# A change to a kernel

A Trainium2 kernel in Tile. Each change is traced through the code before it is run; then its result is given, and at the end why.

## The inputs

The reference program's inputs, by name, type and shape:

~~~text
L0_attn_x: float32 [8, 512, 128]
L0_attn_wq1: float32 [64, 64]
L0_attn_bq1: float32 [64]
L0_attn_wk1: float32 [64, 64]
L0_attn_bk1: float32 [64]
L0_attn_wv1: float32 [64, 64]
L0_attn_bv1: float32 [64]
L0_attn_wo1: float32 [64, 64]
L0_attn_bo1: float32 [64]
L0_attn_wq2: float32 [64, 64]
L0_attn_bq2: float32 [64]
L0_attn_wk2: float32 [64, 64]
L0_attn_bk2: float32 [64]
L0_attn_wv2: float32 [64, 64]
L0_attn_bv2: float32 [64]
L0_attn_wo2: float32 [64, 64]
L0_attn_bo2: float32 [64]
L0_attn_g1: float32 [64]
L0_attn_be1: float32 [64]
L0_attn_g2: float32 [64]
L0_attn_be2: float32 [64]
L0_attn_w_ff1: float32 [512, 128]
L0_attn_b_ff1: float32 [512]
L0_attn_w_ff2: float32 [128, 512]
L0_attn_b_ff2: float32 [128]
L0_attn_g_ff: float32 [128]
L0_attn_be_ff: float32 [128]
L0_ffn_Wg: float32 [128, 16]
L0_ffn_w1: float32 [16, 128, 512]
L0_ffn_w2: float32 [16, 512, 128]
L1_attn_Wq: float32 [128, 128]
L1_attn_Wk: float32 [128, 128]
L1_attn_Wv: float32 [128, 128]
L1_attn_Wo: float32 [128, 128]
L1_ffn_gate_w: float32 [8, 128]
L1_ffn_gate_b: float32 [8]
L1_ffn_w0: float32 [8, 256, 128]
L1_ffn_b0: float32 [8, 256]
L1_ffn_w1: float32 [8, 256, 128]
L1_ffn_b1: float32 [8, 256]
L1_ffn_w2: float32 [8, 128, 256]
L1_ffn_b2: float32 [8, 128]
~~~

## The kernel

This version passes the check below. Parts that the changes do not touch are left out, as marked.

~~~python
from contextlib import ExitStack, nullcontext
import ml_dtypes
import numpy as np
import concourse.bass as bass
import concourse.tile as tile
from concourse import mybir
from concourse.masks import make_identity
from concourse._compat import with_exitstack
F32 = mybir.dt.float32
BF16 = mybir.dt.bfloat16
I32 = mybir.dt.int32
AF = mybir.ActivationFunctionType
ALU = mybir.AluOpType
AX = mybir.AxisListType
PSUM = bass.MemoryType.PSUM
DRAM = bass.MemoryType.DRAM
P = 128
B, S, D = 8, 512, 128
T = B * S
NT = T // P
TB = S // P
DH = 64
DK = 8
NH = 16
EPS = 1e-5
DFF = 512
E0, F0 = 16, 512
CAP = T // E0
E1, H1 = 8, 256
NEG = -1.0e30
MAGIC = float(0x5F3759DF)
BLK = 256
NB = 2 * T // BLK + E1 - 1
RS = T + BLK
XW = D + 1
NSLOT = E1 * RS + E1 * BLK
PK = 3 * H1 + 4 + D
NTERM = 6
KSC = 61
LEAD = 12
LAG = 2
NQUAD = 16 * 16
_ROWS = [("bv", D), ("bo", D), ("g12", D), ("be12", D), ("bff2", D), ("gff", D), ("beff", D), ("gate_b", E1)]
_ROW_AT = {}
for _name, _n in _ROWS:
    _ROW_AT[_name] = (sum(n for _, n in _ROWS[: len(_ROW_AT)]), _n)
NROW = sum(n for _, n in _ROWS)
@with_exitstack
def recurrent_moe_kernel(ctx: ExitStack, tc: tile.TileContext, a: dict, out: bass.AP):
    nc = tc.nc
    pool = lambda name, bufs, **kw: ctx.enter_context(tc.tile_pool(name=name, bufs=bufs, **kw))
    const = pool("const", 1)
    work = pool("work", 2)
    dram = pool("dram", 1, space=DRAM)
    dram2 = pool("dram2", 2, space=DRAM)
    p_s1 = pool("p_s1", 2, space=PSUM)
    p_s2 = pool("p_s2", 3, space=PSUM)
    p_av = pool("p_av", 1, space=PSUM)
    p_pj = pool("p_pj", 2, space=PSUM)
    def bank(shape, name):
        return p_pj.tile(shape, F32, tag="pj", name=name)
    def wt(shape, name, dt=F32, tag=None, bufs=2):
        return work.tile(shape, dt, tag=tag or name, name=name, bufs=bufs)
    def ct(shape, name, dt=F32):
        return const.tile(shape, dt, name=name)
    x = ct([P, NT, D], "x")
    for b in range(B):
        nc.sync.dma_start(
            out=x[:, b * TB : (b + 1) * TB, :],
            in_=a["x"][b * S : (b + 1) * S, :].rearrange("(n p) d -> p n d", p=P),
        )
    ident = ct([P, P], "ident")
    make_identity(nc, ident)
    def load(name, shape, dt=F32):
        t = ct(shape, name, dt)
        nc.scalar.dma_start(out=t, in_=a[name])
        return t
    holt = wt([P, TB, S], "hTf", bufs=1)[:, 0:2, :].rearrange("p a b -> p (a b)")[:, 0 : S + (TB - 1) * P]
    nc.scalar.dma_start(out=holt, in_=a["holt"])
    wqkvo = [load("wqkvo0", [P, 4, P])]
    bqk = load("bqk0", [P, 2])
    wg = load("Wg", [P, E0])
    rows = ct([P, NROW], "rows")
    nc.scalar.dma_start(out=rows, in_=a["rows"].partition_broadcast(P))
    def row(name, n=TB):
        at, width = _ROW_AT[name]
        return rows[:, at : at + width].unsqueeze(1).to_broadcast([P, n, width])
    stk = []
    for i in range(2):
        q = ct([P, 8, S], f"qst{i}", BF16)
        k = ct([P, 8, S], f"kst{i}", BF16)
        stk.append((q, k))
    wqkvo.append(load("wqkvo1", [P, 4, P]))
# ... lines 94 to 98 left out
    for i in range(2):
        v = ct([P, TB, 2, 8, 32], f"vbuf{i}")
        nc.gpsimd.memset(v, 0.0)
        for c in range(2):
            nc.gpsimd.memset(v[:, :, c, :, 16 + c : 17 + c], 1.0)
        vbuf.append(v)
    before = ct([P, P], "before")
    nc.gpsimd.memset(before, 1.0)
    nc.gpsimd.affine_select(
        out=before, in_=before, pattern=[[1, P]], compare_op=ALU.is_gt, fill=0.0, base=0, channel_multiplier=-1
    )
    ones = ct([P, P], "ones")
    nc.gpsimd.memset(ones, 1.0)
    dmask = ct([P, S], "dmask")
    nc.gpsimd.memset(dmask, 0.0)
    nc.gpsimd.affine_select(
        out=dmask[:, S - P : S], in_=dmask[:, S - P : S], pattern=[[-1, P]], compare_op=ALU.is_ge, fill=NEG,
        base=0, channel_multiplier=1,
    )
    z = ct([P, NT, D], "z")
    xn = ct([P, NT, D], "xn")
    gw = ct([P, NT], "gw")
    gidx = ct([P, NT], "gidx", I32)
    w01 = ct([P, 2, NT], "w01")
    msb = [ct([P, 64], f"msb{i}") for i in range(2)]
    slots = dram.tile([2 * T, D], F32, name="slots")
    eout = dram.tile([T, D], F32, name="eout")
    slots1 = dram.tile([NSLOT, XW], F32, name="slots1")
    acc1 = dram.tile([2 * T + 2 * E1 * BLK, D], F32, name="acc1")
    scatters = {"slots": [], "slots1": [], "acc1": []}
    def scattered(name, ins):
        tc.declare_no_dep(ins.ins, group=name, reason="distinct rows")
        tc.add_to_no_dep_group(name, ins.ins)
        scatters[name].append(ins.ins)
    def behind(name, ins):
        for i in scatters[name]:
            tc.add_manual_dep(
                ins.ins, i.name, mybir.DependencyInfo(mybir.DependencyClass.Sync, mybir.DependencyReason.DATA)
            )
    first_e, last_e = 10.0, 82.0
    first_b, last_b = 16 * B + 40.0, 248.0
    def tiles(b):
        return slice(b * TB, (b + 1) * TB)
    def stats_of(srcs, name, into):
        n = len(srcs)
        mv = wt([P, n, 2], f"mv_{name}", bufs=4)
        for k, src in enumerate(srcs):
            st = wt([P, 6], "bnst", bufs=4)
            nc.vector.bn_stats(st, src)
            nc.vector.bn_aggr(mv[:, k, :], st)
            if k % 2 and k + 1 < n:
                yield
        v, y, t = (wt([P, n], f"n{c}_{name}", bufs=4 if c == "y" else 2) for c in "vyt")
        nc.gpsimd.tensor_scalar_add(v, mv[:, :, 1], EPS)
        nc.gpsimd.tensor_scalar(y.bitcast(I32), v.bitcast(I32), -0.5, MAGIC, ALU.mult, ALU.add)
        for _ in range(3):
            nc.gpsimd.tensor_mul(t, y, y)
            nc.gpsimd.tensor_mul(t, t, v)
            nc.gpsimd.tensor_scalar(t, t, -0.5, 1.5, ALU.mult, ALU.add)
            nc.gpsimd.tensor_mul(y, y, t)
        into[name] = mv, y
    def normalized(dsts, srcs, stats, eng):
        mv, rs = stats
        for k, (dst, src) in enumerate(zip(dsts, srcs)):
            eng.tensor_scalar(dst, src, mv[:, k, 0:1], rs[:, k : k + 1], ALU.subtract, ALU.mult)
            yield
    def transposes(src, name):
        pt = bank([P, S], f"pt_{name}")
        for i in range(TB):
            nc.tensor.transpose(pt[:, i * P : (i + 1) * P], src[:, i, :], ident)
        return pt
    chains, running, done = [], [], set()
    def chain(*steps):
        chains.append(list(steps))
    def spread(steps, start, end):
        n = len(steps)
        steps = [(start + (end - start) * (i + 0.5) / n, fn) for i, fn in enumerate(steps) if fn is not None]
        chain(*((t, *fn) if isinstance(fn, tuple) else (t, fn, True) for t, fn in steps))
    def light(fn):
        return (fn, False)
    def advance(entry):
        try:
            next(entry[0])
        except StopIteration:
            entry[1].pop(0)
            return False
        return True
    def start(c):
        g = c[0][1]()
        if g is None:
            c.pop(0)
            return
        entry = (g, c)
        if advance(entry):
            running.append(entry)
    def gap(time):
        running[:] = [e for e in running if advance(e)]
        heavy = 0
        while True:
            busy = [e[1] for e in running]
            ready = [c for c in chains if c and c[0][0] <= time and not any(c is x for x in busy)]
            ready = [c for c in ready if not c[0][2] or heavy == 0 or (heavy == 1 and c[0][0] < time - 1.0)]
            if not ready:
                return
            c = min(ready, key=lambda c: c[0][0])
            heavy += c[0][2]
            start(c)
    zTs, stks = {}, {}
    def prep(s):
        layer, b = divmod(s, B)
        w = wqkvo[layer]
        def inputs():
            if layer == 0:
                pt = transposes(z[:, tiles(b), :], "z")
                zT = wt([P, S], "zT")
                nc.scalar.copy(zT, pt)
            else:
                zT = z[:, tiles(b), :].rearrange("p n d -> p (n d)")
            zTs[s] = zT
            stks[s] = dram2.tile([2, NTERM, P, S], BF16, tag="stk", name="stk")
        def side(j):
# ... lines 220 to 238 left out
            d = stks[s][j]
            terms = [(0, 3, 0), (3, 2, 1), (5, 1, 2)] if j == 0 else [(0, -3, 0), (3, -2, 0), (5, -1, 0)]
            for first, n, part in terms:
                dst = d[first : first + abs(n)].rearrange("r o t -> o r t")
                if n > 0:
                    src = pc[:, part : part + 1, :].to_broadcast([P, n, S])
                else:
                    src = pc[:, 0:-n, :]
                nc.sync.dma_start(out=dst, in_=src)
        def stacks():
            for j in range(2):
                t = stk[s % 2][j]
                src = stks[s][j].rearrange("r (d h p) t -> h (r d) p t", d=DK, h=2)
                for h in range(2):
                    nc.sync.dma_start(out=t[64 * h : 64 * h + NTERM * DK], in_=src[h])
                    if b < 2:
                        nc.scalar.dma_start(
                            out=t[64 * h + NTERM * DK : 64 * h + 64], in_=a["ext"][layer, j, h]
                        )
            done.add(("stacks", s))
        def values():
            pv = bank([P, TB, 2, 8, DK], "pv")
# ... lines 261 to 265 left out
            for c in range(2):
                dst = vbuf[s % 2][:, :, c, :, c * DK : (c + 1) * DK]
                if layer == 0:
                    bias = row("bv").rearrange("p i (c t d) -> p i c t d", c=2, t=8)[:, :, c]
                    nc.vector.tensor_tensor(dst, pv[:, :, c], bias, ALU.add)
                else:
                    nc.vector.tensor_copy(dst, pv[:, :, c])
            if layer == 0:
                nc.gpsimd.tensor_add(z[:, tiles(b), :], z[:, tiles(b), :], row("bo"))
            done.add(("values", s))
        t = 16 * (s - 1)
        if s == 0:
            return [inputs, lambda: side(0), lambda: side(1), stacks, values]
        t0, t1, t2 = (-LEAD + 1.0, -LEAD + 3.0, -LEAD + 5.0) if s == 1 else (t - 7.0, t - 5.0, t - 3.0)
        chain(
            (t0, inputs, True), (t1, lambda: side(0), True), (t2, lambda: side(1), True),
            (t + 0.1, stacks, False), (t + LAG + 0.6, values, True),
        )
    def head(u, c, t):
        half, tt = divmod(t, 2)
        return half, 4 * u + 2 * tt + c
    def score1(s, u, qt, c, t):
        q, k = stk[s % 2]
        half, hp = head(u, c, t)
        assert ("stacks", s) in done
        w = (qt + 1) * P if s >= B else S
        r = slice(64 * half, 64 * half + KSC)
        ps = p_s1.tile([P, S], F32, tag="s1", name="s1")
        nc.tensor.matmul(ps[:, 0:w], q[r, hp, qt * P : (qt + 1) * P], k[r, hp, 0:w], start=True, stop=True)
        col = 32 * u + t * 8 + c * 4 + qt
        dst = msb[s % 2][:, col : col + 1]
        if s < B:
            nc.vector.tensor_reduce(out=dst, in_=ps, axis=AX.X, op=ALU.max)
        else:
            junk = wt([P, S], "junk", BF16, bufs=1)
            nc.vector.tensor_tensor_reduce(
                out=junk[:, 0:w], in0=ps[:, 0:w], in1=dmask[:, S - w : S], scale=1.0, scalar=-3.0e38,
                op0=ALU.add, op1=ALU.max, accum_out=dst,
            )
    def flush(s, u):
# ... lines 306 to 316 left out
        d = dram2.tile([3, 32, P], BF16, tag="mxd", name="mxd")
        nc.sync.dma_start(out=d.rearrange("c r t -> r c t"), in_=mp)
        for h in range(2):
            nc.sync.dma_start(
                out=q[64 * h + KSC : 64 * h + 64, 4 * u : 4 * u + 4, :],
                in_=d[:, 16 * h : 16 * h + 16, :].rearrange("c (p n) t -> c p (n t)", p=4),
            )
        done.add(("flush", s, u))
    escale = float(DK**-0.5)
    avs, ets, ons = {}, {}, {}
    def score2(s, u, kt, c, t):
        q, k = stk[s % 2]
        half, hp = head(u, c, t)
        assert ("flush", s, u) in done
        q0 = kt * P if s >= B else 0
        w = S - q0
        r = slice(64 * half, 64 * half + 64)
        if t == 0:
            ets[s, u, kt, c] = wt([P, 4, S], "et", bufs=3)
        ps = p_s2.tile([P, S], F32, tag="s2", name="s2")
        nc.tensor.matmul(ps[:, 0:w], k[r, hp, kt * P : (kt + 1) * P], q[r, hp, q0:S], start=True, stop=True)
        et = ets[s, u, kt, c]
        nc.scalar.activation(et[:, t, 0:w], ps[:, 0:w], AF.Exp, scale=escale)
        if t == 3 and s >= B:
            nc.gpsimd.affine_select(
                out=et[:, :, 0:P], in_=et[:, :, 0:P], pattern=[[0, 4], [1, P]], compare_op=ALU.is_ge, fill=0.0,
                base=0, channel_multiplier=-1,
            )
    def weigh(s, u, kt, c):
        assert ("values", s) in done
        q0 = kt * P if s >= B else 0
        w = S - q0
        if kt == 0 and c == 0:
            avs[s, u] = p_av.tile([P, S], F32, tag="av", name="av")
        av = avs[s, u]
        et = ets.pop((s, u, kt, c))
        for t in range(4):
            nc.tensor.matmul(
                av[32 * t : 32 * t + 32, q0:S], vbuf[s % 2][:, kt, c, 4 * u + t, :], et[:, t, 0:w],
                start=(kt == 0 and c == 0), stop=(kt == TB - 1 and c == 1),
            )
    ots = {}
    def gathered(s, u):
        ot = wt([P, S], "ot")
        nc.scalar.copy(ot, avs.pop((s, u)))
        ots[s, u] = ot
    def outputs(s, u):
        ot = ots.pop((s, u))
        po = bank([P, TB, 4, 32], "po")
        for i in range(TB):
            nc.tensor.transpose(po[:, i].rearrange("p t e -> p (t e)"), ot[:, i * P : (i + 1) * P], ident)
        rc = wt([P, TB, 4, 2], "rc")
        nc.vector.reciprocal(rc, po[:, :, :, 16:18])
        if u == 0:
            ons[s] = wt([P, TB, D], "on")
        on = ons[s]
        for c in range(2):
            dst = on[:, :, 64 * u : 64 * u + 64].rearrange("p i (t c d) -> p i t c d", t=4, c=2)[:, :, :, c]
            nc.vector.tensor_tensor(
                dst, po[:, :, :, c * DK : (c + 1) * DK],
                rc[:, :, :, c : c + 1].to_broadcast([P, TB, 4, DK]), ALU.mult,
            )
    onTs = {}
    def out_turned(s):
        pt = transposes(ons.pop(s), "on")
        onT = wt([P, S], "onT", tag="yT", bufs=1)
        nc.scalar.copy(onT, pt)
        onTs[s] = onT
    def projected(s):
        onT = onTs.pop(s)
        pr = bank([P, TB, D], "pr")
        for i in range(TB):
            nc.tensor.matmul(
                pr[:, i, :], onT[:, i * P : (i + 1) * P], wqkvo[s // B][:, 3, :], start=True, stop=True
            )
        return pr
    def tail_a(b):
        st = {}
        yb = z[:, tiles(b), :]
        def residual():
            pr = projected(b)
            nc.vector.tensor_tensor(yb, pr, yb, ALU.add)
        halves = [z[:, b * TB + i, m * DH : (m + 1) * DH] for i in range(TB) for m in range(2)]
        wholes = [z[:, b * TB + i, :] for i in range(TB)]
        def stats12():
            yield from stats_of(halves, "12", st)
        def norms():
            yield from normalized(halves, halves, st["12"], nc.gpsimd)
            nc.gpsimd.tensor_mul(yb, yb, row("g12"))
            yield
            nc.gpsimd.tensor_add(yb, yb, row("be12"))
        def turned():
            pt = transposes(yb, "y")
            st["yT"] = wt([P, S], "yT", bufs=1)
            nc.scalar.copy(st["yT"], pt)
            st["hT"] = wt([P, TB, S], "hTf", bufs=1)
            nc.gpsimd.tensor_add(yb, yb, row("bff2"))
        def hidden(c):
            ph = bank([P, S], "ph_f")
            nc.tensor.matmul(ph, wff1[:, c * P : (c + 1) * P], st["yT"], start=True, stop=True)
            nc.scalar.activation(st["hT"][:, c, :], ph, AF.Relu, bias=bff1[:, c : c + 1], scale=1.0)
        def back(i):
            po = bank([P, D], "po_f")
            for c in range(DFF // P):
                nc.tensor.matmul(
                    po, st["hT"][:, c, i * P : (i + 1) * P], wff2[:, c, :], start=(c == 0), stop=(c == DFF // P - 1)
                )
            nc.vector.tensor_tensor(yb[:, i, :], po, yb[:, i, :], ALU.add)
        def stats():
            yield from stats_of(wholes, "f", st)
        def norm():
            yield from normalized(wholes, wholes, st["f"], nc.gpsimd)
            nc.gpsimd.tensor_mul(yb, yb, row("gff"))
            yield
            nc.gpsimd.tensor_add(yb, yb, row("beff"))
            done.add(("tail", b))
        t = 16 * (b + 1) + LAG + 1.0
        steps = [(t + 0.4, lambda: out_turned(b), True), (t + 1.0, residual, True), (t + 1.4, stats12, False)]
        steps += [(t + 4.0, norms, False), (t + 7.0, turned, True)]
        steps += [(t + 7.6 + 0.5 * c, lambda c=c: hidden(c), True) for c in range(DFF // P)]
        steps += [(t + 9.8 + 0.5 * i, lambda i=i: back(i), True) for i in range(TB)]
        chain(*steps, (t + 11.8, stats, False), (t + 14.0, norm, False))
    run1 = ct([P, E1], "run1")
    nc.gpsimd.memset(run1, 0.0)
    rev1 = ct([P, TB, E1], "rev1")
    nc.gpsimd.iota(
        rev1, pattern=[[0, TB], [-1, E1]], base=E1, channel_multiplier=0, allow_small_or_imprecise_dtypes=True
    )
    base1 = ct([P, TB, E1], "base1")
    nc.gpsimd.iota(
        base1, pattern=[[0, TB], [RS, E1]], base=0, channel_multiplier=0, allow_small_or_imprecise_dtypes=True
    )
    def tail_b(b):
        st = {}
        yb, xb = z[:, tiles(b), :], x[:, tiles(b), :]
        def fetch():
            assert ("tail", b) in done and ("experts",) in done
            gm = wt([P, TB, D], "gm")
            for i in range(TB):
                j = b * TB + i
                nc.gpsimd.indirect_dma_start(
                    out=gm[:, i, :], out_offset=None, in_=eout,
                    in_offset=bass.IndirectOffsetOnAxis(ap=gidx[:, j : j + 1], axis=0),
                )
                yield
            st["gm"] = gm
        def gates():
            gm = st["gm"]
            th = wt([P, TB, D], "th", bufs=1)
            for i in range(TB):
                nc.scalar.activation(th[:, i, :], gm[:, i, :], AF.Tanh, scale=gw[:, b * TB + i : b * TB + i + 1])
            st["th"] = th
        def combine():
            gm, th = st["gm"], st["th"]
            nc.vector.scalar_tensor_tensor(gm, th, 1.0, gm, ALU.add, ALU.mult)
            yield
            for i in range(TB):
                j = b * TB + i
                nc.vector.scalar_tensor_tensor(gm[:, i, :], gm[:, i, :], gw[:, j : j + 1], z[:, j, :], ALU.mult, ALU.mult)
                if i % 2:
                    yield
            nc.vector.tensor_add(xb, xb, gm)
        def stats():
            xs = wt([P, 2, TB, XW], "xs", bufs=1)
            nc.gpsimd.iota(
                xs.bitcast(I32)[:, :, :, D], pattern=[[T, 2], [P, TB]], base=b * S, channel_multiplier=1
            )
            st["xs"] = xs
            yield from stats_of([x[:, b * TB + i, :] for i in range(TB)], "f", st)
        def norm():
            xs = st["xs"]
            for h in range(2):
                i = slice(2 * h, 2 * h + 2)
                mv, rs = st["f"]
                for i in (2 * h, 2 * h + 1):
                    nc.vector.tensor_scalar(
                        xs[:, 0, i, 0:D], x[:, b * TB + i, :], mv[:, i, 0:1], rs[:, i : i + 1], ALU.subtract, ALU.mult
                    )
                yield
            nc.scalar.copy(xs[:, 1, :, 0:D], xs[:, 0, :, 0:D])
        def turned():
            pt = bank([P, S], "pt_x1")
            for i in range(TB):
                nc.tensor.transpose(pt[:, i * P : (i + 1) * P], st["xs"][:, 0, i, 0:D], ident)
            nc.scalar.copy(yb.rearrange("p n d -> p (n d)"), pt)
            done.add(("input", b))
        def logits():
            pl = bank([P, TB, E1], "pl1")
# ... lines 505 to 512 left out
            for n in range(2):
                oh = hot[:, n]
                wide = lambda t: t.unsqueeze(2).to_broadcast([P, TB, E1])
                nc.vector.tensor_reduce(out=tops[:, n, :], in_=lg, axis=AX.X, op=ALU.max)
                nc.vector.tensor_tensor(oh, lg, wide(tops[:, n, :]), ALU.is_equal)
                yield
                nc.vector.tensor_mul(oh, oh, rev1)
                nc.vector.tensor_reduce(out=fst, in_=oh, axis=AX.X, op=ALU.max)
                yield
                nc.vector.tensor_tensor(oh, oh, wide(fst), ALU.is_equal)
# ... lines 523 to 558 left out
            nc.vector.tensor_copy(gi, go)
            st["gi"] = gi
        def send(n):
            for i in range(TB):
                k = n * TB + i
                scattered("slots1", nc.gpsimd.indirect_dma_start(
                    out=slots1, out_offset=bass.IndirectOffsetOnAxis(ap=st["gi"][:, k : k + 1], axis=0),
                    in_=st["xs"][:, n, i, :], in_offset=None,
                ))
                yield
            if n:
                done.add(("sent", b))
        t = max(last_e + 1.0 + 8.0 * b, 16 * (b + 1) + LAG + 17.0)
        chain(
            (t, fetch, False), (t + 2.5, gates, False), (t + 3.1, combine, False), (t + 4.2, stats, False),
            (t + 6.8, norm, False), (t + 7.6, turned, True), (t + 8.4, logits, True), (t + 10.4, places, True),
            (t + 12.6, lambda: send(0), False), (t + 13.6, lambda: send(1), False),
        )
    def expert(e):
        st = {}
        def loads():
            st["w1"] = wt([P, F0], "w1", tag="w1")
            nc.sync.dma_start(out=st["w1"], in_=a["w1"][e])
            st["w2"] = wt([P, F0 // P, D], "w2", tag="w2")
            nc.sync.dma_start(out=st["w2"], in_=a["w2"][e].rearrange("(c p) m -> p c m", p=P))
            st["xe"] = wt([P, CAP // P, D], "xe", tag="xe")
            behind("slots", nc.sync.dma_start(
                out=st["xe"], in_=slots[e * CAP : (e + 1) * CAP, :].rearrange("(n p) d -> p n d", p=P)
            ))
        def turned():
            pt = bank([P, CAP], "pt_xe")
            for i in range(CAP // P):
                nc.tensor.transpose(pt[:, i * P : (i + 1) * P], st["xe"][:, i, :], ident)
            st["xeT"] = wt([P, CAP], "xeT", tag="xeT")
            nc.vector.tensor_copy(st["xeT"], pt)
            st["hT"] = wt([P, F0 // P, CAP], "heT", tag="heT", bufs=1)
        def hidden(c):
            ph = bank([P, 2, CAP], "ph_e")
            for i in range(2):
                nc.tensor.matmul(
                    ph[:, i, :], st["w1"][:, (c + i) * P : (c + i + 1) * P], st["xeT"], start=True, stop=True
                )
            nc.scalar.activation(st["hT"][:, c : c + 2, :], ph, AF.Relu)
        def back(i):
            po = bank([P, D], "po_e")
            for c in range(F0 // P):
# ... lines 605 to 607 left out
            if i == 0:
                st["eo"] = wt([P, CAP // P, D], "eo", tag="eo")
            eo = st["eo"]
            nc.scalar.copy(eo[:, i, :], po)
            if i == CAP // P - 1:
                nc.sync.dma_start(
                    out=eout[e * CAP : (e + 1) * CAP, :].rearrange("(n p) d -> p n d", p=P), in_=eo
                )
                if e == E0 - 1:
                    done.add(("experts",))
        w = (last_e - first_e) / E0
        t = first_e + w * e
        chain((t - w * 0.7, loads, False))
        spread([turned, None, lambda: hidden(0), lambda: hidden(2), None, lambda: back(0), lambda: back(1)], t, t + w * 1.1)
    tab = {}
    nc.sync.dma_start(
        out=slots1[E1 * RS :, :].rearrange("(k r) d -> k (r d)", r=BLK), in_=a["pads"][E1:].rearrange("k r d -> k (r d)")
    )
    def in_turn():
        return tc.issue_after(tab["last"].ins) if "last" in tab else nullcontext()
    def table():
        f = lambda shape, name: wt(shape, name, tag=f"tb_{name}", bufs=1)
        steps = T // BLK
        thr = f([P, E1, steps], "thr")
        nc.gpsimd.iota(
            thr, pattern=[[0, E1], [BLK, steps]], base=0, channel_multiplier=0, allow_small_or_imprecise_dtypes=True
        )
        nc.vector.tensor_tensor(thr, run1.unsqueeze(2).to_broadcast([P, E1, steps]), thr, ALU.is_gt)
        nblk = f([P, E1], "nblk")
        nc.vector.tensor_reduce(out=nblk, in_=thr, axis=AX.X, op=ALU.add)
        cum = f([P, E1], "cum")
        nc.vector.tensor_copy(cum, nblk)
        for e in range(1, E1):
            nc.vector.tensor_add(cum[:, e : e + 1], cum[:, e : e + 1], cum[:, e - 1 : e])
        num = f([P, NB], "num")
        nc.gpsimd.iota(num, pattern=[[1, NB]], base=0, channel_multiplier=0, allow_small_or_imprecise_dtypes=True)
        past = f([P, NB, E1], "past")
        nc.vector.tensor_tensor(
            past, cum.unsqueeze(1).to_broadcast([P, NB, E1]), num.unsqueeze(2).to_broadcast([P, NB, E1]), ALU.is_le
        )
        res = f([P, 2 * NB + E1], "res")
        ex = f([P, NB], "ex")
        nc.vector.tensor_reduce(out=ex, in_=past, axis=AX.X, op=ALU.add)
        nc.vector.tensor_tensor(past, past, nblk.unsqueeze(1).to_broadcast([P, NB, E1]), ALU.mult)
        done = f([P, NB], "done")
        nc.vector.tensor_reduce(out=done, in_=past, axis=AX.X, op=ALU.add)
        nc.vector.tensor_sub(done, num, done)
        nc.vector.tensor_scalar(done, done, float(BLK), None, ALU.mult)
        nc.vector.scalar_tensor_tensor(res[:, 0:NB], ex, float(RS), done, ALU.mult, ALU.add)
        nc.vector.tensor_single_scalar(res[:, NB : 2 * NB], ex, float(E1 - 1), ALU.min)
        nc.vector.tensor_tensor(res[:, 2 * NB :], run1, base1[:, 0, :], ALU.add)
        ti = wt([P, 2 * NB + E1], "ti", I32, bufs=1)
        nc.vector.tensor_copy(ti, res)
        tab["t"] = ti
        for e in range(E1):
            with in_turn():
                at_row = nc.sync.value_load(ti[0:1, 2 * NB + e : 2 * NB + e + 1], min_val=0, max_val=NSLOT - BLK)
                tab["last"] = nc.sync.dma_start(out=slots1[bass.ds(at_row, BLK), :], in_=a["pads"][e])
                behind("slots1", tab["last"])
    def block(i):
        st = {}
        def loads():
            ti = tab["t"]
            st["x"] = wt([P, 2, XW], "xb", tag="xe")
            with in_turn():
                r = nc.sync.value_load(ti[0:1, i : i + 1], min_val=0, max_val=NSLOT - BLK)
                e = nc.sync.value_load(ti[0:1, NB + i : NB + i + 1], min_val=0, max_val=E1 - 1)
                st["w"] = xn[:, 16 + 8 * (i % 2) : 24 + 8 * (i % 2), :].rearrange("p n d -> p (n d)")[:, 0:PK]
                nc.sync.dma_start(
                    out=st["x"], in_=slots1[bass.ds(r, BLK), :].rearrange("(n p) d -> p n d", p=P)
                )
                tab["last"] = nc.sync.dma_start(
                    out=st["w"], in_=a["pack"][bass.ds(e, 1)].rearrange("o p k -> p (o k)")
                )
        def turned():
            pt = bank([P, BLK], "pt_xb")
            for n in range(2):
                nc.tensor.transpose(pt[:, n * P : (n + 1) * P], st["x"][:, n, 0:D], ident)
            st["xT"] = wt([P, BLK], "xbT", tag="xeT")
            nc.scalar.copy(st["xT"], pt)
            st["hb"] = wt([P, 2], "hb")
            nc.scalar.mul(st["hb"], st["w"][:, 3 * H1 + 2 : 3 * H1 + 4], 0.5)
            st["act"] = wt([P, 2, BLK], "act", tag="w1")
        def hidden(c):
            w = st["w"]
            ph = bank([P, 2, BLK], "ph_b")
            for j in (1, 0):
                nc.tensor.matmul(
                    ph[:, j, :], w[:, j * H1 + c * P : j * H1 + (c + 1) * P], st["xT"], start=True, stop=True
                )
            b0 = w[:, 3 * H1 + c : 3 * H1 + c + 1]
            b1 = w[:, 3 * H1 + 2 + c : 3 * H1 + 3 + c]
            both = wt([P, 2, BLK], "thb", tag="w2")
            th, h0 = both[:, 0], both[:, 1]
            nc.scalar.activation(th, ph[:, 1, :], AF.Tanh, bias=st["hb"][:, c : c + 1], scale=0.5)
            nc.scalar.activation(h0, ph[:, 0, :], AF.Identity, bias=b0, scale=1.0)
            yield
            nc.vector.scalar_tensor_tensor(h0, ph[:, 1, :], b1, h0, ALU.add, ALU.mult)
            nc.vector.scalar_tensor_tensor(st["act"][:, c, :], th, 1.0, h0, ALU.add, ALU.mult)
        def back():
            w2 = st["w"][:, 2 * H1 : 3 * H1].rearrange("p (c d) -> p c d", c=2)
            po = bank([P, 2, D], "po_b")
            for n in range(2):
                for c in range(2):
                    nc.tensor.matmul(
                        po[:, n, :], st["act"][:, c, n * P : (n + 1) * P], w2[:, c, :], start=(c == 0), stop=(c == 1)
                    )
            ob = wt([P, 2, D], "ob", tag="eo")
            b2 = st["w"][:, 3 * H1 + 4 :].unsqueeze(1).to_broadcast([P, 2, D])
            nc.vector.scalar_tensor_tensor(ob, po, 0.5, b2, ALU.mult, ALU.add)
            st["ob"] = ob
        def scatter():
            ob = st["ob"]
            for n in range(2):
                scattered("acc1", nc.gpsimd.indirect_dma_start(
                    out=acc1,
                    out_offset=bass.IndirectOffsetOnAxis(ap=st["x"].bitcast(I32)[:, n, D : D + 1], axis=0),
                    in_=ob[:, n, :], in_offset=None,
                ))
                yield
        w = (last_b - first_b) / NB
        t = first_b + w * i
        chain((t - 0.62 * w, loads, False))
        spread(
            [turned, None, lambda: hidden(0), lambda: hidden(1), None, None, back, None, light(scatter)], t, t + 1.35 * w
        )
    def stored1(b):
        pr = projected(B + b)
        nc.scalar.copy(z[:, tiles(b), :], pr)
        done.add(("kept", b))
    def finish(b):
        st = {}
        def loads():
            g = xn[:, 8 * (b % 2) : 8 * (b % 2) + 8, :].rearrange("p (m n) d -> p m n d", m=2)
            for n in range(2):
                r0 = n * T + b * S
                behind("acc1", nc.sync.dma_start(
                    out=g[:, n], in_=acc1[r0 : r0 + S, :].rearrange("(n p) d -> p n d", p=P)
                ))
            st["g"] = g
        def mix():
            g = st["g"]
            assert ("kept", b) in done
            for i in range(TB):
                j = b * TB + i
# ... lines 753 to 760 left out
        def close():
            g = st["g"]
            nc.vector.scalar_tensor_tensor(g[:, 0], g[:, 1], 1.0, g[:, 0], ALU.add, ALU.mult)
            nc.vector.scalar_tensor_tensor(g[:, 0], z[:, tiles(b), :], 0.5, g[:, 0], ALU.mult, ALU.mult)
            yield
            nc.vector.tensor_add(g[:, 0], g[:, 0], x[:, tiles(b), :])
            nc.sync.dma_start(
                out=out[b * S : (b + 1) * S, :].rearrange("(n p) d -> p n d", p=P), in_=g[:, 0]
            )
        t = max(16 * (B + b + 1) + LAG + 3.0, last_b + 3.0 + 1.2 * b)
        chain((t, loads, False), (t + 1.0, mix, False), (t + 1.8, close, False))
    st0 = {}
    def stats0(b):
        return stats_of([x[:, b * TB + i, :] for i in range(TB)], "f0", st0.setdefault(b, {}))
    def norm0(b):
        yield from normalized(
            [xn[:, b * TB + i, :] for i in range(TB)], [x[:, b * TB + i, :] for i in range(TB)], st0[b]["f0"],
            nc.vector,
        )
        nc.scalar.copy(z[:, tiles(b), 0:DH], xn[:, tiles(b), 0:DH])
        done.add(("norm0", b))
    def smooth(b):
        assert ("norm0", b) in done and ("norm0", b + 1) in done
        ph = bank([P, TB, 2, DH], "ph_holt")
        xv = xn.rearrange("p (b i) d -> p b i d", i=TB)
        for i in range(TB):
            for j in range(i + 1):
                w = holt[:, i * P : (i + 1) * P] if j == 0 else holt[:, S + (i - j) * P : S + (i - j + 1) * P]
                nc.tensor.matmul(
                    ph[:, i], w, xv[:, b : b + 2, j, 0:DH], start=(j == 0), stop=(j == i)
                )
        for k in range(2):
            nc.scalar.copy(z[:, tiles(b + k), DH:D], ph[:, :, k, :])
# ... lines 794 to 804 left out
    def wide(t):
        return t.unsqueeze(2).to_broadcast([P, NT, E0])
    def route_consts():
        nc.gpsimd.memset(runs, 1.0)
        nc.gpsimd.memset(runs[:, :, 0:1], 0.0)
        nc.gpsimd.iota(
            rev, pattern=[[0, NT], [-1, E0]], base=E0, channel_multiplier=0, allow_small_or_imprecise_dtypes=True
        )
    def turned0(b):
        pt = transposes(xn[:, tiles(b), :], "xn")
        st0["x", b] = wt([P, S], "r1")
        nc.scalar.copy(st0["x", b], pt)
    def logits0(b):
        xT = st0["x", b]
        pl = bank([P, TB, E0], "pl")
        for i in range(TB):
            nc.tensor.matmul(pl[:, i, :], xT[:, i * P : (i + 1) * P], wg, start=True, stop=True)
        nc.scalar.copy(lg[:, tiles(b), :], pl)
    small = {n: ct([P, NT], f"rt_{n}") for n in ("top", "gate", "first", "loc", "valid", "base", "go", "spare")}
    sidx = ct([P, NT], "sidx", I32)
    def route0():
# ... lines 826 to 833 left out
        nc.vector.tensor_mul(oh, oh, rev)
        nc.vector.tensor_reduce(out=first, in_=oh, axis=AX.X, op=ALU.max)
        nc.vector.tensor_tensor(oh, oh, wide(first), ALU.is_equal)
        nc.vector.tensor_reduce(out=gate, in_=sh, axis=AX.X, op=ALU.add)
# ... lines 838 to 846 left out
        nc.tensor.matmul(pin, before, oh, start=True, stop=True)
        nc.vector.tensor_tensor(sh, pin, incl.rearrange("p e j -> p j e"), ALU.add)
        nc.vector.tensor_mul(sh, sh, oh)
        nc.vector.tensor_reduce(out=loc, in_=sh, axis=AX.X, op=ALU.add)
        nc.vector.tensor_single_scalar(valid, loc, float(CAP), ALU.is_lt)
        nc.vector.scalar_tensor_tensor(gw, gate, 0.5, valid, ALU.mult, ALU.mult)
        nc.vector.tensor_scalar(base, first, -float(CAP), float(E0 * CAP), ALU.mult, ALU.add)
        nc.vector.tensor_add(go, base, loc)
        nc.vector.tensor_sub(go, go, spare)
        nc.vector.tensor_mul(go, go, valid)
        nc.vector.tensor_add(go, go, spare)
        nc.vector.tensor_copy(sidx, go)
        nc.vector.tensor_single_scalar(loc, loc, float(CAP - 1), ALU.min)
        nc.vector.tensor_add(loc, loc, base)
        nc.vector.tensor_copy(gidx, loc)
    def dispatch0(b):
        for j in range(b * TB, (b + 1) * TB):
            scattered("slots", nc.gpsimd.indirect_dma_start(
                out=slots, out_offset=bass.IndirectOffsetOnAxis(ap=sidx[:, j : j + 1], axis=0),
                in_=xn[:, j, :], in_offset=None,
            ))
    def straight(fn):
        for _ in fn() or ():
            pass
    for fn in [lambda: stats0(0), lambda: stats0(1), lambda: norm0(0), lambda: norm0(1), lambda: smooth(0), *prep(0)]:
        straight(fn)
    route_consts()
    for s in range(1, 2 * B):
        prep(s)
    for b in range(B):
        t = -LEAD + 0.8 * b
        steps = [(t - 1.6, lambda b=b: stats0(b), False), (t + 0.2, lambda b=b: norm0(b), False)] if b >= 2 else []
        chain(*steps, (t + 1.4, lambda b=b: turned0(b), True), (t + 2.0, lambda b=b: logits0(b), True))
        if b % 2 and b > 1:
            chain((t + 1.5, lambda b=b: smooth(b - 1), True))
    t = -LEAD + 8.2
    chain((t, route0, True), *((t + 0.5, lambda b=b: dispatch0(b), False) for b in range(B)))
    for s in range(2 * B):
        for u in range(2):
            chain((16 * s - LEAD + 8 * (u + 1) + 0.4, lambda s=s, u=u: flush(s, u), True))
            chain((16 * s + 8 * (u + 1) + LAG + 0.6, lambda s=s, u=u: outputs(s, u), True))
    for e in range(E0):
        expert(e)
    for b in range(B):
        tail_a(b)
        tail_b(b)
    chain((first_b - 3.0, table, False))
    for i in range(NB):
        block(i)
    for b in range(B):
        t = 16 * (B + b + 1) + LAG + 1.4
        chain((t, lambda b=b: out_turned(B + b), True), (t + 0.6, lambda b=b: stored1(b), True))
        finish(b)
    def parts(g):
        s, n = divmod(g, 16)
        u, n = divmod(n, 8)
        kt, c = divmod(n, 2)
        return s, u, kt, c
    E = mybir.EngineType
    ctx.enter_context(tc.manual_schedule(engines={E.PE, E.Activation, E.DVE, E.SP}))
    for g in range(-LEAD, NQUAD + LAG):
        for i, t in enumerate((0, 2, 1, 3)):
            if 0 <= g < NQUAD:
                score2(*parts(g), t)
            if g + LEAD < NQUAD:
                score1(*parts(g + LEAD), t)
            if i == 1 and LAG <= g:
                weigh(*parts(g - LAG))
                if (g - LAG) % 8 == 7:
                    gathered(*divmod((g - LAG) // 8, 2))
            gap(g + i / 4)
    g = float(NQUAD + LAG)
    while running or any(chains):
        gap(g)
        g += 0.25
def _holt_matrix():
# ... lines 923 to 928 left out
    for t in range(1, S):
# ... lines 930 to 934 left out
        m[t] = level
    return np.concatenate([m[:, 0:P].T, m[P:, P : 2 * P].T], axis=1).astype(np.float32)
def _extra_rows():
    bf = ml_dtypes.bfloat16
# ... lines 939 to 942 left out
    for h in range(NH):
# ... lines 944 to 953 left out
        for i in range(TB):
            e[1, 0, half, 6 + i, hp, i * P : i * P + P // 2] = 1.0
            e[1, 1, half, 6 + i, hp, i * P + P // 2 : (i + 1) * P] = -65536.0
    return e
def _pads():
    p = np.zeros((2 * E1, BLK, XW), np.float32)
    p[:, :, D] = np.arange(2 * T, 2 * T + 2 * E1 * BLK, dtype=np.int32).view(np.float32).reshape(2 * E1, BLK)
    return p
_ORDER = np.array(
    [[[8 * (t // 2) + 4 * u + 2 * (t % 2) + c for c in range(2)] for t in range(4)] for u in range(2)]
)
def _laid_out(z):
    def both(k):
        w = np.zeros((D, D), z["L0_attn_wq1"].dtype)
        for m in range(2):
            w[m * DH : (m + 1) * DH, m * DH : (m + 1) * DH] = z[f"L0_attn_{k}{m + 1}"].T
        return w
    def pair(k):
        return np.concatenate([z[f"L0_attn_{k}1"], z[f"L0_attn_{k}2"]])
# ... lines 973 to 975 left out
    def qkvo(q, k, v, o):
        return np.stack([q[:, by_feature], k[:, by_feature], v[:, by_place], o[by_output]], axis=1)
    def columns(v):
        return v.reshape(-1, P).T
# ... lines 980 to 1007 left out
def kernel(**inputs):
# ... lines 1009 to 1012 left out
    for name, v in _laid_out({k: np.asarray(v) for k, v in inputs.items()}).items():
        arrays[f"in_{name}_dram"] = v
        args[name] = nc.dram_tensor(
            f"in_{name}_dram", v.shape, mybir.dt.from_np(v.dtype), kind="ExternalInput"
        ).ap()
    out = nc.dram_tensor("out_dram", (T, D), F32, kind="ExternalOutput").ap()
# ... lines 1019 to 1023 left out
~~~

## The check

Each version is built for the chip and then run in the instruction-level simulator with its race detector on. The run must end, and the outputs must be finite and agree with the reference within bounds. A version can fail by a data race, a semaphore race, a deadlock, NaN or inf, wrong values, a read of memory that it has not written, or a refusal by the build. The simulator fills memory that was never written with NaN and refuses most reads of bytes that still belong to an earlier tile. Tile gives a tile its slot at its first write; tiles of one tag take their slots in the order in which the code first writes them, while other ready work may be reordered; a deadlock over slots is found when the kernel is built.

## Change 1, to the kernel above

~~~diff
--- before.py
+++ after.py
@@ -1,4 +1,4 @@
-from contextlib import ExitStack, nullcontext
+from contextlib import ExitStack
 import ml_dtypes
 import numpy as np
 import concourse.bass as bass
@@ -53,12 +53,10 @@
     work = pool("work", 2)
     dram = pool("dram", 1, space=DRAM)
     dram2 = pool("dram2", 2, space=DRAM)
-    p_s1 = pool("p_s1", 2, space=PSUM)
-    p_s2 = pool("p_s2", 3, space=PSUM)
+    p_s1 = p_s2 = p_pj = pool("p_s1", 7, space=PSUM)
     p_av = pool("p_av", 1, space=PSUM)
-    p_pj = pool("p_pj", 2, space=PSUM)
     def bank(shape, name):
-        return p_pj.tile(shape, F32, tag="pj", name=name)
+        return p_pj.tile(shape, F32, tag="sc", name=name)
     def wt(shape, name, dt=F32, tag=None, bufs=2):
         return work.tile(shape, dt, tag=tag or name, name=name, bufs=bufs)
     def ct(shape, name, dt=F32):
@@ -125,18 +123,21 @@
     eout = dram.tile([T, D], F32, name="eout")
     slots1 = dram.tile([NSLOT, XW], F32, name="slots1")
     acc1 = dram.tile([2 * T + 2 * E1 * BLK, D], F32, name="acc1")
+    spacer = ct([1, 1], "spacer")
     scatters = {"slots": [], "slots1": [], "acc1": []}
     def scattered(name, ins):
         tc.declare_no_dep(ins.ins, group=name, reason="distinct rows")
         tc.add_to_no_dep_group(name, ins.ins)
         scatters[name].append(ins.ins)
+        if ins.ins.engine == mybir.EngineType.Pool:
+            nc.gpsimd.memset(spacer, 0.0)
     def behind(name, ins):
         for i in scatters[name]:
             tc.add_manual_dep(
                 ins.ins, i.name, mybir.DependencyInfo(mybir.DependencyClass.Sync, mybir.DependencyReason.DATA)
             )
     first_e, last_e = 10.0, 82.0
-    first_b, last_b = 16 * B + 40.0, 248.0
+    first_b, last_b = 16 * B + 38.0, 248.0
     def tiles(b):
         return slice(b * TB, (b + 1) * TB)
     def stats_of(srcs, name, into):
@@ -290,7 +291,7 @@
         assert ("stacks", s) in done
         w = (qt + 1) * P if s >= B else S
         r = slice(64 * half, 64 * half + KSC)
-        ps = p_s1.tile([P, S], F32, tag="s1", name="s1")
+        ps = p_s1.tile([P, S], F32, tag="sc", name="s1")
         nc.tensor.matmul(ps[:, 0:w], q[r, hp, qt * P : (qt + 1) * P], k[r, hp, 0:w], start=True, stop=True)
         col = 32 * u + t * 8 + c * 4 + qt
         dst = msb[s % 2][:, col : col + 1]
@@ -333,7 +334,7 @@
         r = slice(64 * half, 64 * half + 64)
         if t == 0:
             ets[s, u, kt, c] = wt([P, 4, S], "et", bufs=3)
-        ps = p_s2.tile([P, S], F32, tag="s2", name="s2")
+        ps = p_s2.tile([P, S], F32, tag="sc", name="s2")
         nc.tensor.matmul(ps[:, 0:w], k[r, hp, kt * P : (kt + 1) * P], q[r, hp, q0:S], start=True, stop=True)
         et = ets[s, u, kt, c]
         nc.scalar.activation(et[:, t, 0:w], ps[:, 0:w], AF.Exp, scale=escale)
@@ -357,7 +358,7 @@
             )
     ots = {}
     def gathered(s, u):
-        ot = wt([P, S], "ot")
+        ot = wt([P, S], "ot", bufs=1)
         nc.scalar.copy(ot, avs.pop((s, u)))
         ots[s, u] = ot
     def outputs(s, u):
@@ -368,7 +369,7 @@
         rc = wt([P, TB, 4, 2], "rc")
         nc.vector.reciprocal(rc, po[:, :, :, 16:18])
         if u == 0:
-            ons[s] = wt([P, TB, D], "on")
+            ons[s] = wt([P, TB, D], "on", bufs=1)
         on = ons[s]
         for c in range(2):
             dst = on[:, :, 64 * u : 64 * u + 64].rearrange("p i (t c d) -> p i t c d", t=4, c=2)[:, :, :, c]
@@ -477,14 +478,13 @@
                     yield
             nc.vector.tensor_add(xb, xb, gm)
         def stats():
-            xs = wt([P, 2, TB, XW], "xs", bufs=1)
+            yield from stats_of([x[:, b * TB + i, :] for i in range(TB)], "f", st)
+        def norm():
+            assert b == 0 or ("sent", b - 1) in done
+            xs = st["xs"] = wt([P, 2, TB, XW], "xs", bufs=1)
             nc.gpsimd.iota(
                 xs.bitcast(I32)[:, :, :, D], pattern=[[T, 2], [P, TB]], base=b * S, channel_multiplier=1
             )
-            st["xs"] = xs
-            yield from stats_of([x[:, b * TB + i, :] for i in range(TB)], "f", st)
-        def norm():
-            xs = st["xs"]
             for h in range(2):
                 i = slice(2 * h, 2 * h + 2)
                 mv, rs = st["f"]
@@ -568,7 +568,7 @@
                 yield
             if n:
                 done.add(("sent", b))
-        t = max(last_e + 1.0 + 8.0 * b, 16 * (b + 1) + LAG + 17.0)
+        t = max(last_e + 1.0 + 9.0 * b, 16 * (b + 1) + LAG + 17.0)
         chain(
             (t, fetch, False), (t + 2.5, gates, False), (t + 3.1, combine, False), (t + 4.2, stats, False),
             (t + 6.8, norm, False), (t + 7.6, turned, True), (t + 8.4, logits, True), (t + 10.4, places, True),
@@ -581,7 +581,7 @@
             nc.sync.dma_start(out=st["w1"], in_=a["w1"][e])
             st["w2"] = wt([P, F0 // P, D], "w2", tag="w2")
             nc.sync.dma_start(out=st["w2"], in_=a["w2"][e].rearrange("(c p) m -> p c m", p=P))
-            st["xe"] = wt([P, CAP // P, D], "xe", tag="xe")
+            st["xe"] = wt([P, CAP // P, D], "xe", tag="xe", bufs=4)
             behind("slots", nc.sync.dma_start(
                 out=st["xe"], in_=slots[e * CAP : (e + 1) * CAP, :].rearrange("(n p) d -> p n d", p=P)
             ))
@@ -623,8 +623,6 @@
     nc.sync.dma_start(
         out=slots1[E1 * RS :, :].rearrange("(k r) d -> k (r d)", r=BLK), in_=a["pads"][E1:].rearrange("k r d -> k (r d)")
     )
-    def in_turn():
-        return tc.issue_after(tab["last"].ins) if "last" in tab else nullcontext()
     def table():
         f = lambda shape, name: wt(shape, name, tag=f"tb_{name}", bufs=1)
         steps = T // BLK
@@ -660,25 +658,20 @@
         nc.vector.tensor_copy(ti, res)
         tab["t"] = ti
         for e in range(E1):
-            with in_turn():
-                at_row = nc.sync.value_load(ti[0:1, 2 * NB + e : 2 * NB + e + 1], min_val=0, max_val=NSLOT - BLK)
-                tab["last"] = nc.sync.dma_start(out=slots1[bass.ds(at_row, BLK), :], in_=a["pads"][e])
-                behind("slots1", tab["last"])
+            at_row = nc.sync.value_load(ti[0:1, 2 * NB + e : 2 * NB + e + 1], min_val=0, max_val=NSLOT - BLK)
+            scattered("slots1", nc.sync.dma_start(out=slots1[bass.ds(at_row, BLK), :], in_=a["pads"][e]))
     def block(i):
         st = {}
         def loads():
             ti = tab["t"]
-            st["x"] = wt([P, 2, XW], "xb", tag="xe")
-            with in_turn():
-                r = nc.sync.value_load(ti[0:1, i : i + 1], min_val=0, max_val=NSLOT - BLK)
-                e = nc.sync.value_load(ti[0:1, NB + i : NB + i + 1], min_val=0, max_val=E1 - 1)
-                st["w"] = xn[:, 16 + 8 * (i % 2) : 24 + 8 * (i % 2), :].rearrange("p n d -> p (n d)")[:, 0:PK]
-                nc.sync.dma_start(
-                    out=st["x"], in_=slots1[bass.ds(r, BLK), :].rearrange("(n p) d -> p n d", p=P)
-                )
-                tab["last"] = nc.sync.dma_start(
-                    out=st["w"], in_=a["pack"][bass.ds(e, 1)].rearrange("o p k -> p (o k)")
-                )
+            st["x"] = wt([P, 2, XW], "xb", tag="xe", bufs=4)
+            r = nc.sync.value_load(ti[0:1, i : i + 1], min_val=0, max_val=NSLOT - BLK)
+            e = nc.sync.value_load(ti[0:1, NB + i : NB + i + 1], min_val=0, max_val=E1 - 1)
+            behind("slots1", nc.sync.dma_start(
+                out=st["x"], in_=slots1[bass.ds(r, BLK), :].rearrange("(n p) d -> p n d", p=P)
+            ))
+            st["w"] = xn[:, 8 * (i % 4) : 8 * (i % 4) + 8, :].rearrange("p n d -> p (n d)")[:, 0:PK]
+            nc.sync.dma_start(out=st["w"], in_=a["pack"][bass.ds(e, 1)].rearrange("o p k -> p (o k)"))
         def turned():
             pt = bank([P, BLK], "pt_xb")
             for n in range(2):
@@ -727,9 +720,9 @@
                 yield
         w = (last_b - first_b) / NB
         t = first_b + w * i
-        chain((t - 0.62 * w, loads, False))
-        spread(
-            [turned, None, lambda: hidden(0), lambda: hidden(1), None, None, back, None, light(scatter)], t, t + 1.35 * w
+        chain(
+            (t - 1.6 * w, loads, False), (t, turned, True), (t + 0.35 * w, lambda: hidden(0), True),
+            (t + 0.65 * w, lambda: hidden(1), True), (t + 1.25 * w, back, True), (t + 1.6 * w, scatter, False),
         )
     def stored1(b):
         pr = projected(B + b)
@@ -890,7 +883,7 @@
     for b in range(B):
         tail_a(b)
         tail_b(b)
-    chain((first_b - 3.0, table, False))
+    chain((first_b - 6.0, table, False))
     for i in range(NB):
         block(i)
     for b in range(B):
@@ -902,8 +895,7 @@
         u, n = divmod(n, 8)
         kt, c = divmod(n, 2)
         return s, u, kt, c
-    E = mybir.EngineType
-    ctx.enter_context(tc.manual_schedule(engines={E.PE, E.Activation, E.DVE, E.SP}))
+    ctx.enter_context(tc.manual_schedule())
     for g in range(-LEAD, NQUAD + LAG):
         for i, t in enumerate((0, 2, 1, 3)):
             if 0 <= g < NQUAD:
~~~

### Trace

1. The hunks in order.
- Import: `nullcontext` goes.
- PSUM: three pools of 2+3+2 become one pool of 7. `bank`, `score1` and `score2` all use tag "sc". `p_av` keeps 1.
- New `spacer` [1,1]; after each Pool scatter comes a Pool `memset(spacer, 0.0)`.
- `first_b` goes from 168 to 166.
- "ot" and "on" go to `bufs=1`.
- `xs` and its iota move from `stats` to `norm`, with an assert on `("sent", b - 1)`. `tail_b` spacing goes from 8 to 9.
- Tag "xe" goes to 4 slots.
- `in_turn` goes. The pads DMAs lose `behind` and join the "slots1" group; block loads gain `behind`.
- Block weights use four regions of `xn`, not two. Block step times change.
- The table moves to `first_b - 6.0`.
- `manual_schedule()` loses its engine list.

2. PSUM space: 7+1 = 8 banks, and a [P,512] fp32 tile is one 2 KiB bank. The Trainium skill gives 8 banks per partition, so this fits exactly. In SBUF, "xe" gains two slots near 1 KiB while "ot" and "on" each lose 2 KiB, so growth is not a concern.

3. Can the shared tag deadlock? With issue in code order, a cycle needs a tile still accessed after seven later "sc" allocations. `score1` and `score2` are read within their own call. `transposes`, `projected`, `outputs`, `logits0`, tail_a's `hidden` and `back` also finish with the bank before any other allocation. Block `hidden(c)` holds `ph` across one `yield`. `gap` first runs `running[:] = [e for e in running if advance(e)]`, so the DVE read comes at the next gap. Between them lie at most the other heavy steps of that gap and one score2/score1 pair, about four allocations, fewer than seven. How long `side`, `logits` and `places` hold a bank is partly in left-out lines and cannot be settled.

4. Two engines in one PSUM bank? A slot's next first write waits on the release of every accessor, and each tile owns a whole bank. Matmuls into a reused bank open with `start=True`. `av` stays in its own pool, so no score can share its bank.

5. "ot" with one slot. `gathered(s,u)` runs at 16s+8u+9.25 and `outputs(s,u)` reads at 16s+8u+10.6; the next `gathered` is at 16s+8u+17.25. For s=0: written 9.25, read 10.6, rewritten 17.25. The reader is emitted first, so the single slot suffices.

6. "on" with one slot. It is first written at 16s+10.6, finished at 16s+18.6, and read by `out_turned` at 16s+19.4 in both layers. The next first write is 16s+26.6. Seven units cover any wait behind heavy steps.

7. `xs` with one slot and Pool in code order. tail_b starts at 83, 92, ..., 137, 147. For b=0, `send(0)` starts at 95.6 and takes five advances; `send(1)` ends near 97.75, and `norm(1)` is at 92+6.8 = 98.8. For b=6 the sends end near 151.75 and `norm(7)` is at 153.8. Does moving the iota leave the id column unwritten? The iota is emitted in `norm` before `turned`, `places` and `send`, and the other columns are written in `norm` as well. The margin is about one unit; left-out yields in `logits` and `places` could consume it, but nothing printed shows that.

8. Table at 160. It reads `run1`, which the left-out `places` lines presumably update. For b=7, `places` starts at 157.4, ten gaps earlier, and heavy work there is sparse (side at 155 and 157, flush at 156.4). `send(0)` is set for 159.6 and must follow `places` in its chain. If the chain runs on time, `run1` is final at 160.

9. `send(1)` for b=7 is emitted from about 160.6, after the pads. Can pads and scatter strike the same rows? The pads start at `run1 + base1`, so they cover e*RS+count to e*RS+count+255; token rows lie below the count if ranks are as intended. Since count ≤ T and RS = T+256, pads end inside the expert's region. The static pads from `E1 * RS` up are separate. Dropping the order is therefore sound by address: "distinct rows" holds for this group.

10. Do block loads see all of those writes? w = 82/39 = 2.10; block 0 loads at 166-3.36 = 162.64. Sends have been emitted by about 161.75 and the eight pads at 160, so `behind("slots1", ...)` lists all 64 scatters and 8 pads with Sync edges. The Trainium skill says two DMAs through one engine are not ordered and only the completion semaphore orders them; these edges supply exactly that wait.

11. The removed `in_turn` gave only issue order on SP. SP is in the manual schedule both before and after, and each `value_load` is followed by its use. The wait removed from the pads is replaced by the edges in step 10.

12. "xe" with four slots: xb(i) loads at t-3.36, its last reader is the second scatter at about t+3.6, and xb(i+4) loads at t+5.05. The reader precedes the reuse. Shared tags: act(i) is read by t+1.25w and act(i+2) is written after t+2.35w; ob(i) is scattered by about t+1.8w and ob(i+2) is written at t+3.25w. These fit two slots.

13. Weights in `xn`: 8*(i%4) reaches 24..31, and NT is 32. PK = 900 fits 1024. w(i) is last read in `back` at t+1.25w, and region i+4 is loaded at t+2.4w. `finish(0)` reuses regions 0 and 1 at 251; block 37's `back` is near 246.4. These are accesses of one tracked tile, so the DMA writes also wait for earlier readers, including the dispatch scatters.

14. Last block: t = 166+38*2.10 = 245.9; scatter starts at 249.3 and its second DMA at about 249.5. `finish(0)` loads at 251, so its `behind("acc1")` list is complete. About 1.5 units remain for delay, and few heavy steps fall there.

15. Pool in code order: every wait is on earlier code, and scratch `v`/`t` are used without a yield. For f0, mv(2) is last read near -9.2 and mv(6) is written at -8.8, so four slots hold. "et" has three slots: weigh(g) at g+2.25, reuse at g+3. `spacer` sits on one partition, so one Q7 core writes it each time; nothing reads it, and a Pool memset in SBUF is legal.

16. No printed line shows a fault. The riskiest new access is pads and scatters into `slots1` without mutual order, closed by their distinct rows and by `behind("slots1", ...)` at each load. Remaining doubt lies in left-out yields: a PSUM tile held too long would deadlock, a late `sent` would trip the assert, and a late `run1` would give wrong values. The forecast is a pass.

Verdict before the run: it passes the check (chance of passing: 70 in 100).

### Result

The version passed the check.

## Why change 1 passed

A near version deadlocked:

~~~text
DeadlockException: Deadlock detected!
Tile xs_5707 (needed by I-5708, InstIota from kernel.py::484) is waiting for a slot of tag 'xs' (without tag= or offset=, a tile's tag is its name) of pool 'work' (bufs=1); all of that tag's slots are held by xs_5225.
Tile s1_5889 (needed by I-5890, InstMatmult from kernel.py::297) is waiting for a slot of tag 's1' (without tag= or offset=, a tile's tag is its name) of pool 'p_s1' (bufs=2); all of that tag's slots are held by s1_5868, s1_5882.
If the tiles on a line above must be live at the same time, raise bufs= for their tag or give some of them another tag.
  line 1014, in kernel: with tile.TileContext(nc) as tc:
~~~

From that version to this one (the hunks that bear on the fault; 11 others are left out):

~~~diff
--- before.py
+++ after.py
@@ -481,12 +479,11 @@
             nc.vector.tensor_add(xb, xb, gm)
         def stats():
-            xs = wt([P, 2, TB, XW], "xs", bufs=1)
+            yield from stats_of([x[:, b * TB + i, :] for i in range(TB)], "f", st)
+        def norm():
+            assert b == 0 or ("sent", b - 1) in done
+            xs = st["xs"] = wt([P, 2, TB, XW], "xs", bufs=1)
             nc.gpsimd.iota(
                 xs.bitcast(I32)[:, :, :, D], pattern=[[T, 2], [P, TB]], base=b * S, channel_multiplier=1
             )
-            st["xs"] = xs
-            yield from stats_of([x[:, b * TB + i, :] for i in range(TB)], "f", st)
-        def norm():
-            xs = st["xs"]
             for h in range(2):
                 i = slice(2 * h, 2 * h + 2)
@@ -572,5 +569,5 @@
             if n:
                 done.add(("sent", b))
-        t = max(last_e + 1.0 + 8.0 * b, 16 * (b + 1) + LAG + 17.0)
+        t = max(last_e + 1.0 + 9.0 * b, 16 * (b + 1) + LAG + 17.0)
         chain(
             (t, fetch, False), (t + 2.5, gates, False), (t + 3.1, combine, False), (t + 4.2, stats, False),
~~~

The easiest break was the single `xs` slot once Pool follows code order. This version has `manual_schedule()`; the near version's line is not printed, but none of the hunks given as bearing on the fault changes it. The original kernel, with the same `xs` in `stats` and spacing 8, listed only `{E.PE, E.Activation, E.DVE, E.SP}`, so Pool could run ready scatters ahead of a waiting iota.

In the near version `stats` first writes `xs`. For b=0, t=83 and the sends start at 95.6 and 96.6; for b=1, t=91 and `stats` starts at 95.2. Pool's iota (I-5708) therefore stands ahead of the scatters that must read the old tile before its slot is released. That fits the message: `xs_5707` waits while `xs_5225` holds the only slot. Which batch the two tiles belong to is not printed. The `s1` line is likely a knock-on.

Here `norm` allocates `xs`, and the spacing is 9. `norm(1)` is due at 98.8; `send(1)` of b=0 ends at 97.75 if its chain is on time. `assert b == 0 or ("sent", b - 1) in done` guarantees that the previous batch's scatters have been emitted. Deciding rule, from the setting and the code: a slot wait must not precede, on an in-order engine, the work that frees the slot.

On a chip. No chip run of this version is shown, and a pass in the simulator leaves that open.

The trace in hindsight. The forecast was right. Step 7 decided it: the sends of b=0 end near 97.75 and `norm(1)` comes at 98.8, so the iota follows the readers of the old `xs`; step 15 named Pool's code order.

Step 14 is false in its "second DMA at about 249.5" and "About 1.5 units remain": the scatter is due at 249.26, the gaps fall on quarters, so the first DMA is at 249.5, the second at 249.75, and 1.25 units remain before 251. Step 13 is false in "`finish(0)` reuses regions 0 and 1": its slice `8 * (b % 2) : 8 * (b % 2) + 8` is region 0 alone, last used by block 36, and region 1 is reused by `finish(1)`, due at 252.2; the order still holds.

Steps 3, 7 and 8 rested partly on left-out lines. The pass settles their doubts: no PSUM tile deadlocked, the `sent` assert held, and no wrong value from a late `run1` appeared.

To carry over. When an engine is moved to code order, check for each single-slot tile that its first write is emitted after every access to the previous tile that this same engine must still issue.
